# A change to a kernel

A Trainium2 kernel in raw Bass. Each change is traced through the code before it is run; then its result is given, and at the end why.

## The inputs

From the reference program:

~~~python
kernel_name = 'mk_early_fusion_d2_tok_img256_r4_0d98c2'
~~~

The reference program's inputs, by name, type and shape:

~~~text
x: float32 [4, 64, 56, 56]
txt: float32 [4, 32, 64]
L0_tok_W1: float32 [576, 64]
L0_tok_b1: float32 [64]
L0_tok_W2: float32 [64, 576]
L0_tok_b2: float32 [576]
L0_tok_W3: float32 [576, 64]
L0_tok_b3: float32 [64]
L0_attn_edge_index: int32 [2, 16384]
L0_attn_Wq: float32 [64, 64]
L0_attn_bq: float32 [64]
L0_attn_Wk: float32 [64, 64]
L0_attn_bk: float32 [64]
L0_attn_Wv: float32 [64, 64]
L0_attn_bv: float32 [64]
L0_attn_Wo: float32 [64, 64]
L0_attn_bo: float32 [64]
L0_attn_gamma: float32 [64]
L0_attn_beta: float32 [64]
L0_ffn_gate_w: float32 [64, 16]
L0_ffn_gate_b: float32 [16]
L0_ffn_w1: float32 [16, 64, 128]
L0_ffn_b1: float32 [16, 128]
L0_ffn_w2: float32 [16, 128, 64]
L0_ffn_b2: float32 [16, 64]
L0_ffn_gamma: float32 [64]
L0_ffn_beta: float32 [64]
L1_attn_Wq: float32 [64, 64]
L1_attn_Wk: float32 [64, 64]
L1_attn_Wv: float32 [64, 64]
L1_ffn_gate_w: float32 [64, 8]
L1_ffn_gate_b: float32 [8]
L1_ffn_W1: float32 [8, 64, 128]
L1_ffn_b1: float32 [8, 128]
L1_ffn_W2: float32 [8, 128, 64]
L1_ffn_b2: float32 [8, 64]
~~~

## The kernel

This version passes the check below. Parts that the changes do not touch are left out, as marked.

~~~python
from contextlib import ExitStack
import concourse.bass as bass
from concourse import mybir
F32 = mybir.dt.float32
F32R = mybir.dt.float32r
BF16 = mybir.dt.bfloat16
F16 = mybir.dt.float16
I32 = mybir.dt.int32
ALU = mybir.AluOpType
ACT = mybir.ActivationFunctionType
X = mybir.AxisListType.X
P = 128
BANK = 512
START = 1
# ... lines 15 to 34 left out
def build(nc, I, out):
    B, C, IH, IW = I["x"].shape
    TXT = I["txt"].shape[1]
    D = C
    IMG = IH * IW
    N = IMG + TXT
    TPB = -(-N // P)
    LAST = N - (TPB - 1) * P
    NPAD = TPB * P
    T = B * TPB
    NCH = T * P // BANK
    TPC = BANK // P
# ... lines 47 to 62 left out
    for name, n in (("tok_w2", G5 * P), ("a0_q", P), ("a0_k", P), ("a0_v", P), ("a0_o", P), ("f0_g", P),
                    ("f0_w1", E0 * P), ("a1_q", P), ("a1_k", P), ("a1_v", P), ("f1_g", P),
# ... lines 65 to 75 left out
    with ExitStack() as ctx:
        def sb(name, shape, dt=F32, stack=ctx):
            return stack.enter_context(nc.sbuf_tensor(name, shape, dt))
        def sem(name):
            return ctx.enter_context(nc.semaphore(name))
        bank = [ctx.enter_context(nc.psum_tensor(f"bank{i}", [P, BANK], F32)) for i in range(8)]
# ... lines 82 to 89 left out
        ident = sb("ident", [P, P])
# ... lines 91 to 106 left out
        def W(name, i=0, n=P):
            return WS[:, cols[name] + i * P:cols[name] + i * P + n]
        def bcol(name, i=0, lo=0, hi=P):
            return bias[lo:hi, rows[name] + i:rows[name] + i + 1]
# ... lines 111 to 157 left out
        def weights_sync(e):
# ... lines 159 to 174 left out
            for lo in (0, D):
                half = WF[lo:lo + D, :]
# ... lines 177 to 186 left out
                load(tok_w2_raw[lo:lo + D, :], I["L0_tok_W2"])
# ... lines 188 to 213 left out
        def weights_gpsimd(e):
# ... lines 215 to 223 left out
            e.memset(ident[:, :], 0.0).then_inc(ident_set, 1)
            e.wait_ge(ident_set, 2)
            e.affine_select(out=ident[:, :], in_=ident[:, :], compare_op=ALU.not_equal, fill=1.0, base=0,
                            pattern=[[-1, P]], channel_multiplier=1).then_inc(ident_set, 1)
            e.wait_ge(ident_set, 3)
            e.tensor_copy(ident_bf[:, :], ident[:, :]).then_inc(ident_set, 1)
# ... lines 230 to 254 left out
        def weights_scalar(e):
            e.wait_ge(w_loaded, 16 * LOADS[0])
            e.wait_ge(tables_turned, 2)
            for i, name in enumerate(("a1_q", "a1_k", "a1_v")):
                for m in (0, D):
                    c = cols[name] + m
                    e.activation(WF[:, c:c + D], bank[5][:, i * D:(i + 1) * D], ACT.Copy).then_inc(w_sorted, 1)
            for g, pair in enumerate(PAIRS):
                for h, tap in enumerate(pair):
                    if tap is not None:
                        c = cols["tok_w2"] + g * P + h * D
                        e.activation(WF[:, c:c + D], tok_w2_raw[:, :].rearrange("p (c t) -> p t c", t=TAPS)[:, tap, :],
                                     ACT.Copy).then_inc(w_sorted, 1)
            e.wait_ge(w_sorted, 6 + TAPS)
            e.activation(WS[:, :], WF[:, :], ACT.Copy).then_inc(w_rounded, 1)
            e.wait_ge(sel_set, 3)
            e.activation(SEL[:, :, :], sel_f[:, :, :], ACT.Copy).then_inc(w_rounded, 1)
            e.wait_ge(tables_turned, 1)
            e.activation(bias[:, :], bank[4][:, 0:NBIAS], ACT.Copy).then_inc(tables_copied, 1)
# ... lines 274 to 299 left out
        def weights_tensor(e):
# ... lines 301 to 314 left out
            e.transpose(bank[4][:, 0:P], brow[:, :], ident[:, :]).then_inc(tables_turned, 1)
            for i in range(3):
                last = e.transpose(bank[5][:, i * D:(i + 1) * D], wt[:, i, :], ident[0:D, 0:D])
            last.then_inc(tables_turned, 1)
            e.wait_ge(edges_cast, 4)
            e.transpose(bank[6][0:1, 0:P], e_max[:, :], ident[:, :]).then_inc(tables_turned, 1)
# ... lines 321 to 349 left out
        def taps(g, u, j, lo=0, hi=ROWS):
            which, o = GROUP[g]
            o += (j * ROWS + lo) * PW
            n = hi - lo
# ... lines 354 to 357 left out
        def tok_tensor(e):
            with e.Fori(0, TURNS) as i:
# ... lines 360 to 372 left out
                def gate_logits(c):
# ... lines 374 to 376 left out
                    for g in range(G5):
# ... lines 378 to 380 left out
                        e.matmul(b[:, 0:CT], W("tok_w2", g), h1_hi[c % 2][:, :], start=True, stop=False)
                        e.matmul(b[:, 0:CT], W("tok_w2", g), h1_lo[c % 2][:, :], start=False, stop=True).then_inc(t_logit, 1)
# ... lines 383 to 399 left out
                for u in range(UB):
                    for k in range(0, TPB, TPC):
# ... lines 402 to 406 left out
                        for t in range(k, min(k + TPC, TPB)):
                            mm = e.transpose(bank[2 + r % 2][:, (t - k) * P:(t - k + 1) * P],
                                             tokT[u][:, t * P:(t + 1) * P], ident[:, :])
# ... lines 410 to 431 left out
        def tok_vector(e):
# ... lines 433 to 435 left out
            with e.Fori(0, TURNS) as i:
                def split(c):
                    e.wait_ge(t_relu, i * UC + (c + 3))
                    e.wait_ge(t_logit, i * (UC * G5) + max(c - 1, 0) * G5 + START)
                    hi = h1_hi[c % 2]
                    e.tensor_copy(hi[:, :], h1[c % 2][:, :]).then_inc(t_halves, 1)
                    e.wait_ge(t_halves, i * UC + (c + 1))
                    e.tensor_tensor(h1_lo[c % 2][:, :], h1[c % 2][:, :], hi[:, :].bitcast(F32),
# ... lines 444 to 468 left out
                for u in range(UB):
                    for k in range(0, TPB, TPC):
# ... lines 471 to 473 left out
                        n, hi = (TPC, P) if whole else (1, IMG % P)
                        e.tensor_copy(H[0:hi, bass.ds(i * (UB * TPB) + (u * TPB + k), n), :],
                                      bank[2 + r % 2][0:hi, :].rearrange("p (t c) -> p t c", c=P)[:, 0:n, 0:D]
# ... lines 477 to 546 left out
        def double_chunk(e, tr, done, k, tokens, n):
            e.wait_ge(tr["turned"], turned_by(tr, done, max(k + 1 - DUPS, 0)))
            e.activation(tr["dup"][k % DUPS][:, 0:n, :, :], tokens.unsqueeze(2).broadcast_to([P, n, 2, D]),
                         ACT.Copy).then_inc(tr["doubled"], 1)
        def turn_chunk(e, tr, done, k, n):
# ... lines 552 to 554 left out
            for t in range(n):
                mm = e.transpose(tr["banks"][k % nb][:, t * P:(t + 1) * P],
                                 tr["dup"][k % DUPS][:, t, :, :].rearrange("p a d -> p (a d)"), ident[:, :])
            mm.then_inc(tr["turned"], 1)
        def high_chunk(e, tr, done, k, n, hi):
            e.wait_ge(tr["turned"], turned_by(tr, done, k + 1))
            e.activation(hi, tr["banks"][k % len(tr["banks"])][:, 0:n * P], ACT.Copy).then_inc(tr["high"], 1)
        def low_chunk(e, tr, done, k, n, hi, lo):
            e.wait_ge(tr["high"], turned_by(tr, done, k + 1))
            e.tensor_tensor(lo, tr["banks"][k % len(tr["banks"])][:, 0:n * P], hi.bitcast(F32),
                            ALU.subtract).then_inc(tr["low"], 1)
        def product(e, out, weights, hi, lo, start=True, stop=True):
            e.matmul(out, weights, hi, start=start, stop=False)
            return e.matmul(out, weights, lo, start=False, stop=stop)
# ... lines 569 to 573 left out
        def ffn(name, E, w2, kind, into, k, C0, N0, P0, L0, norms):
# ... lines 575 to 615 left out
            def a_tensor(e):
                with e.Fori(0, TURNS_A) as i:
                    for u in range(TURN + 2):
                        if u < TURN:
                            turn_chunk(e, tr, i * TURN, u, TPC)
                        if 1 <= u <= TURN:
# ... lines 622 to 624 left out
                            product(e, bank[3 + v % 2][:, :], W(name + "_g"), XH[v % 2][:, :], XL[v % 2][:, :]).then_inc(g_logit, 1)
                        if u >= 2:
# ... lines 627 to 629 left out
                            for t in range(TPC):
                                mm = e.transpose(bank[5 + v % 2][:, t * P:(t + 1) * P],
                                                 LT[v % 2][:, t * P:(t + 1) * P], ident[:, :])
# ... lines 633 to 662 left out
            def b_vector(e):
# ... lines 664 to 674 left out
                def best(oh, values, top):
                    ch.link(e.tensor_reduce(top, values, X, ALU.max))
                    ch.link(e.tensor_tensor(oh, values, over_e(top), ALU.is_equal))
# ... lines 678 to 737 left out
            def c_tensor(e):
                def turn_tokens(c):
                    e.wait_ge(w_ready, c + C0)
                    e.wait_ge(x_doubled, c + (C0 + 1))
                    for t in range(TPC):
                        mm = e.transpose(bank[6][:, t * P:(t + 1) * P],
                                         x_dup[:, t, :, :].rearrange("p a d -> p (a d)"), ident[:, :])
                    mm.then_inc(x_turned, 1)
                def turn_weights(c, par):
                    e.wait_ge(x_low, c + (C0 + 1))
                    e.wait_ge(ext_ready, c + (C0 + 1))
                    for t in range(TPC):
                        mm = e.transpose(bank[6][:, t * P:(t + 1) * P], ext[par][:, t, :], ident[:, :])
                    mm.then_inc(w_turned, 1)
                def hidden(c, par, x):
# ... lines 753 to 755 left out
                    product(e, bank[r][:, :], W(name + "_w1", x), XH[par][:, :], XL[par][:, :]).then_inc(h_ready, 1)
# ... lines 757 to 772 left out
                def turn_out(c, par):
                    e.wait_ge(y_added, c + C0)
                    e.wait_ge(summed, c * ADDS + (P0 - C0 + ADDS))
                    for t in range(TPC):
                        mm = e.transpose(bank[7][:, t * P:(t + 1) * P], total[par][:, t * P:(t + 1) * P], ident[:, :])
# ... lines 778 to 802 left out
            def copy_spread(e, c, p):
# ... lines 804 to 809 left out
                else:
                    e.activation(wb[p % 2][:, :], bank[2 + p % 2][:, :], ACT.Copy).then_inc(wb_copied, 1)
# ... lines 812 to 836 left out
            def c_scalar(e):
                def weights_in(c, par):
# ... lines 839 to 841 left out
                    e.activation(GS[par][:, :], bank[6][:, :], ACT.Copy).then_inc(w_ready, 1)
                def double(c):
                    e.wait_ge(x_turned, c + C0)
                    e.activation(x_dup[:, :, :, :], tiles(Y, c).unsqueeze(2).broadcast_to([P, TPC, 2, D]),
                                 ACT.Copy).then_inc(x_doubled, 1)
                def high(c, par):
# ... lines 848 to 850 left out
                    e.activation(XH[par][:, :], bank[6][:, :], ACT.Copy).then_inc(x_high, 1)
# ... lines 852 to 937 left out
        SPANS = [(c, min(BANK, NPAD - c)) for c in range(0, NPAD, BANK)]
        NS = len(SPANS)
        LATER = [(c // P, w // P) for c, w in SPANS[1:]]
# ... lines 941 to 956 left out
        def later_tensor(e):
            with e.Fori(0, B // VB) as i:
                for u in range(VT + 3):
                    if u < VT:
                        turn_chunk(e, v_tr, i * VT, u, LATER[u % NV][1])
                    if 1 <= u <= VT:
# ... lines 963 to 966 left out
                        product(e, bank[2 + s % 2][:, 0:w], W("a0_v"), vXH[s % 2][:, 0:w], vXL[s % 2][:, 0:w]
                                ).then_inc(VS["v_ready"], 1)
                    if 2 <= u <= VT + 1:
# ... lines 970 to 973 left out
                        product(e, bank[4 + s % 2][:, 0:w], W("a0_o"), vVH[s % 2][:, 0:w], vVL[s % 2][:, 0:w]
                                ).then_inc(VS["o_ready"], 1)
                    if u >= 3:
# ... lines 977 to 979 left out
                        for t in range(LATER[s % NV][1]):
                            mm = e.transpose(bank[6 + s % 2][:, t * P:(t + 1) * P], vot[s % 2][:, t * P:(t + 1) * P], ident[:, :])
# ... lines 982 to 1047 left out
        a_names = ("vx_set qkv_ready q_biased k_biased v_biased q_high q_low k_high k_low v_turned v_stored "
# ... lines 1049 to 1056 left out
        def a0_tensor(e):
            with e.Fori(0, B) as i:
                turn_chunk(e, a_tr, i, 0, TPC)
                e.wait_ge(a_tr["low"], turned_by(a_tr, i, 1))
                for j, name in enumerate("qkv"):
                    product(e, bank[2 + j][:, :], W("a0_" + name), AH[:, 0:BANK], AL[:, 0:BANK]).then_inc(A["qkv_ready"], 1)
                e.wait_ge(A["v_biased"], i + (1 + START))
                for t in range(TPC):
                    mm = e.transpose(bank[7][:, t * P:(t + 1) * P], vf[:, t * P:(t + 1) * P], ident[:, :])
                mm.then_inc(A["v_turned"], 1)
# ... lines 1067 to 1074 left out
                def turn_probs(n):
# ... lines 1076 to 1079 left out
                    for t in range(TPC):
                        mm = e.transpose(b[:, t * P:(t + 1) * P], prob[n % PR][:, t * P:(t + 1) * P], ident[:, :])
# ... lines 1082 to 1092 left out
                e.wait_ge(A["k_low"], i + (1 + START))
                e.wait_ge(A["vx_set"], 2 + START)
                e.wait_ge(A["v_stored"], i + (1 + START))
# ... lines 1096 to 1104 left out
                for t in range(TPC):
# ... lines 1106 to 1109 left out
                    for g in range(2):
                        mm = e.transpose(bank[t % 2][:, g * P:(g + 1) * P], oT[:, g, t * P:(t + 1) * P], ident[:, :])
                    mm.then_inc(A["o_turned"], 1)
                    if t >= 1:
                        e.wait_ge(A["att_ready"], i * TPC + (t + START))
                        e.transpose(bank[2][:, (t - 1) * P:t * P], att[(t - 1) % 2][:, :, :].rearrange("p a d -> p (a d)"),
                                    ident[:, :]).then_inc(A["att_turned"], 1)
                e.wait_ge(A["att_ready"], i * TPC + (TPC + START))
                e.transpose(bank[2][:, (TPC - 1) * P:BANK], att[(TPC - 1) % 2][:, :, :].rearrange("p a d -> p (a d)"),
                            ident[:, :]).then_inc(A["att_turned"], 1)
                e.wait_ge(A["att_low"], i + (1 + START))
                product(e, bank[3][:, :], W("a0_o"), AH[:, :], AL[:, :]).then_inc(A["w_ready"], 1)
                e.wait_ge(A["w_biased"], i + (1 + START))
                for t in range(TPC):
                    mm = e.transpose(bank[5][:, t * P:(t + 1) * P], ot[:, t * P:(t + 1) * P], ident[:, :])
                mm.then_inc(A["w_turned"], 1)
        def a0_scalar(e):
            with e.Fori(0, B) as i:
# ... lines 1128 to 1130 left out
                e.wait_ge(A["qkv_ready"], i * 3 + (2 + START))
                e.activation(kf[:, :], bank[3][:, :], ACT.Identity, bias=bcol("a0_bk")).then_inc(A["k_biased"], 1)
                e.wait_ge(A["qkv_ready"], i * 3 + (3 + START))
# ... lines 1134 to 1142 left out
                for g in range(2):
                    e.wait_ge(A["o_ready"], i * HEADS + 4 * (g + 1) + START)
                    e.activation(oT[:, g, :], bank[6 + g][:, :], ACT.Copy).then_inc(A["o_copied"], 1)
                e.wait_ge(A["att_turned"], i * TPC + (TPC + START))
                e.activation(AH[:, 0:BANK], bank[2][:, :], ACT.Copy).then_inc(A["att_high"], 1)
                e.wait_ge(A["w_ready"], i + (1 + START))
                e.activation(ot[:, :], bank[3][:, :], ACT.Identity, bias=bcol("a0_bo")).then_inc(A["w_biased"], 1)
        def copy_probs(e, i, n, done):
# ... lines 1151 to 1155 left out
            if done == "p_copied_a":
                e.activation(dst, src, ACT.Copy).then_inc(A[done], 1)
            else:
                e.tensor_copy(dst, src).then_inc(A[done], 1)
        def a0_vector(e):
            with e.Fori(0, B) as i:
                low_chunk(e, a_tr, i, 0, TPC, AH[:, :], AL[:, :])
                e.wait_ge(A["qkv_ready"], i * 3 + (1 + START))
# ... lines 1164 to 1169 left out
                e.tensor_copy(ks[:, :], kf[:, :]).then_inc(A["k_high"], 1)
                e.wait_ge(A["k_high"], i + (1 + START))
                e.tensor_tensor(ks[D:P, :], kf[D:P, :], ks[D:P, :].bitcast(F32), ALU.subtract).then_inc(A["k_low"], 1)
                e.wait_ge(A["vx_set"], 2 + START)
                e.wait_ge(A["v_turned"], i + (1 + START))
                e.tensor_copy(vx[:, :, :, 0:DH], bank[7][:, :].rearrange("p (t c) -> p t c", c=P)[:, :, 0:D]
                              .rearrange("p t (h d) -> p t h d", d=DH)).then_inc(A["v_stored"], 1)
                e.wait_ge(A["k_low"], i + (1 + START))
# ... lines 1178 to 1233 left out
        FS = dict(zip(f_names.split(), A.values()))
# ... lines 1235 to 1244 left out
        def far_tensor(e):
            e.sem_inc(FS["hot_used"], 2)
            with e.Fori(0, TPB) as q:
                with e.Fori(0, E_PER // 2) as j:
                    e.wait_ge(FS["zeroed"], q + (1 + START))
                    for u in range(2):
                        e.wait_ge(FS["hot_ready"], q * SLOTS + j * 2 + (u + 1 + START))
                        for k, (c, w) in enumerate(SPANS):
# ... lines 1253 to 1256 left out
                for k, (c, w) in enumerate(SPANS):
# ... lines 1258 to 1260 left out
                with e.Fori(0, B) as b:
# ... lines 1262 to 1264 left out
                    for m in range(JOBS):
                        n = SPANS[m][1] // P if m < NS else 1
                        e.wait_ge(FS["job_done"], r * JOBS + (m + 1 + START))
                        e.wait_ge(FS["doubled"], r * JOBS + (m + 1 + START))
                        for t in range(n):
                            mm = e.transpose(bank[0][:, t * P:(t + 1) * P],
                                             f_dup[:, t, :, :].rearrange("p a d -> p (a d)"), ident[:, :])
                        mm.then_inc(FS["turned"], 1)
                        e.wait_ge(FS["low"], r * JOBS + (m + 1 + START))
                        mm = product(e, bank[1][:, 0:n * P], W("a0_k" if m < NS else "a0_q"), f_xh[:, 0:n * P], f_xl[:, 0:n * P])
                        if m < NS:
                            for t in range(n):
                                v = bank[2][:, t * D:(t + 1) * D]
                                e.matmul(v, f_xh[:, t * P:(t + 1) * P], W("a0_v", 0, D), start=True, stop=False)
                                mm = e.matmul(v, f_xl[:, t * P:(t + 1) * P], W("a0_v", 0, D), start=False, stop=True)
                        mm.then_inc(FS["projected"], 1)
                    with e.Fori(0, HEADS) as h:
                        u = r * HEADS + h
                        e.wait_ge(FS["kh_ready"], u * 2 + (2 + START))
                        for k, (c, w) in enumerate(SPANS):
# ... lines 1285 to 1288 left out
                        for k, (c, w) in enumerate(SPANS):
                            e.wait_ge(FS["expd"], u * NS + (k + 1 + START))
                            for t in range(w // P):
                                mm = e.transpose(bank[k][:, t * P:(t + 1) * P], f_prob[:, c + t * P:c + (t + 1) * P], ident[:, :])
# ... lines 1293 to 1299 left out
                    e.transpose(bank[0][:, 0:P], f_att[:, :, :].rearrange("p a d -> p (a d)"), ident[:, :]
                                ).then_inc(FS["att_turned"], 1)
                    e.wait_ge(FS["att_low"], r + (1 + START))
                    e.matmul(bank[1][:, 0:D], f_ah[:, :], W("a0_o", 0, D), start=True, stop=False)
                    e.matmul(bank[1][:, 0:D], f_al[:, :], W("a0_o", 0, D), start=False, stop=True).then_inc(FS["out_ready"], 1)
        def far_scalar(e):
            with e.Fori(0, TPB) as q:
                with e.Fori(0, B) as b:
                    r = q * B + b
                    for m in range(JOBS):
                        e.wait_ge(FS["job_done"], r * JOBS + (m + 1 + START))
                        n = SPANS[m][1] // P if m < NS else 1
                        first = b * TPB + m * TPC if m < NS else b * TPB + q
                        e.activation(f_dup[:, 0:n, :, :], Y[:, bass.ds(first, n), :].unsqueeze(2).broadcast_to([P, n, 2, D]),
                                     ACT.Copy).then_inc(FS["doubled"], 1)
                        e.wait_ge(FS["turned"], r * JOBS + (m + 1 + START))
                        e.activation(f_xh[:, 0:n * P], bank[0][:, 0:n * P], ACT.Copy).then_inc(FS["high"], 1)
                    with e.Fori(0, HEADS) as h:
                        u = r * HEADS + h
                        e.wait_ge(FS["max_ready"], u + (1 + START))
                        for k, (c, w) in enumerate(SPANS):
                            e.activation(f_prob[:, c:c + w], bank[k][:, 0:w], ACT.Exp, bias=f_nm[:, NS:NS + 1]
                                         ).then_inc(FS["expd"], 1)
                        for k, (c, w) in enumerate(SPANS):
                            e.wait_ge(FS["p_turned"], u * NS + (k + 1 + START))
                            e.activation(f_prob[:, c:c + w], bank[k][:, 0:w], ACT.Copy).then_inc(FS["copied"], 1)
                    e.wait_ge(FS["att_turned"], r + (1 + START))
                    e.activation(f_ah[:, :], bank[0][:, 0:P], ACT.Copy).then_inc(FS["att_high"], 1)
        def far_vector(e):
# ... lines 1329 to 1331 left out
            for k, (c, w) in enumerate(SPANS):
# ... lines 1333 to 1336 left out
            with e.Fori(0, TPB) as q:
# ... lines 1338 to 1340 left out
                def hot_keys(buf, ids):
                    for k, (c, w) in enumerate(SPANS):
# ... lines 1343 to 1353 left out
                for k, (c, w) in enumerate(SPANS):
                    s.mark(e.tensor_scalar(fmask[:, c:c + w], bank[k][:, 0:w], 0.5, MASKED, ALU.is_lt, ALU.mult))
                s.wait()
                s.link(e.memset(fmask[:, N:NPAD], MASKED))
                s.close()
                e.tensor_scalar(eq[:, :], eq[:, :], float(-P), None, ALU.add)
                e.tensor_scalar(selfk[:, :], selfk[:, :], float(P), None, ALU.add).then_inc(FS["mask_ready"], 1)
                with e.Fori(0, B) as b:
                    r = q * B + b
                    e.wait_ge(FS["mask_ready"], q + (1 + START))
                    s = Chain(e, FS["unit_dve"], START, r, UNIT_LINKS)
                    for m in range(JOBS):
                        n = SPANS[m][1] // P if m < NS else 1
                        w = n * P
                        e.wait_ge(FS["high"], r * JOBS + (m + 1 + START))
                        e.tensor_tensor(f_xl[:, 0:w], bank[0][:, 0:w], f_xh[:, 0:w].bitcast(F32), ALU.subtract
                                        ).then_inc(FS["low"], 1)
                        e.wait_ge(FS["projected"], r * JOBS + (m + 1 + START))
                        if m < NS:
                            c = SPANS[m][0]
                            s.link(e.tensor_scalar(f_kf[:, 0:w], bank[1][:, 0:w], bcol("a0_bk"), None, ALU.add))
                            s.link(e.tensor_copy(f_ks[:, c:c + w], f_kf[:, 0:w]))
                            s.mark(e.tensor_tensor(f_ks[D:P, c:c + w], f_kf[D:P, 0:w], f_ks[D:P, c:c + w].bitcast(F32),
                                                   ALU.subtract))
                            for t in range(n):
                                a = e.tensor_tensor(f_vt[:, m * TPC + t, :, 0:DH],
                                                    bank[2][:, t * D:(t + 1) * D].rearrange("p (h d) -> p h d", d=DH),
                                                    row_bias[:, 0, :].rearrange("p (h d) -> p h d", d=DH), ALU.add)
                            s.link(a)
                        else:
                            s.link(e.tensor_scalar(f_qf[:, :], bank[1][:, 0:P], bcol("a0_bq"), SCALE, ALU.add, ALU.mult))
                            s.link(e.tensor_copy(f_qh[:, :], f_qf[:, :]))
                            s.link(e.tensor_tensor(f_ql[:, :], f_qf[:, :], f_qh[:, :].bitcast(F32), ALU.subtract))
                        e.sem_inc(FS["job_done"], 1)
                    with e.Fori(0, HEADS) as h:
                        u = r * HEADS + h
                        e.tensor_scalar(f_kh[:, :], f_ks[:, :].bitcast(F32), head_rows[:, bass.ds(h, 1)], None, ALU.mult
                                        ).then_inc(FS["kh_ready"], 1)
                        e.tensor_copy(f_vh[:, :, :], f_vt[:, :, bass.ds(h, 1), :].rearrange("p t h d -> p t (h d)")
                                      ).then_inc(FS["kh_ready"], 1)
                        ch = Chain(e, FS["head_dve"], START, u, HEAD_LINKS)
                        for k, (c, w) in enumerate(SPANS):
                            e.wait_ge(FS["scored"], u * NS + (k + 1 + START))
                            a = e.tensor_reduce(f_nm[:, k:k + 1], bank[k][:, 0:w], X, ALU.max, negate=True)
                        ch.link(a)
                        e.tensor_reduce(f_nm[:, NS:NS + 1], f_nm[:, 0:NS], X, ALU.min).then_inc(FS["max_ready"], 1)
                        e.wait_ge(FS["attended"], u + (1 + START))
                        ch.link(e.reciprocal(f_rs[:, :], bank[7][:, DH:DH + 1]))
                        for g in range(2):
                            a = e.tensor_scalar(f_att[:, g, bass.ds(h * DH, DH)], bank[7][:, 0:DH], f_rs[:, :], None, ALU.mult)
                        ch.link(a)
                        ch.close()
                    e.sem_inc(FS["att_ready"], 1)
                    e.wait_ge(FS["att_high"], r + (1 + START))
                    e.tensor_tensor(f_al[:, :], bank[0][:, 0:P], f_ah[:, :].bitcast(F32), ALU.subtract).then_inc(FS["att_low"], 1)
                    e.wait_ge(FS["out_ready"], r + (1 + START))
                    o = far_out[:, bass.ds(b * TPB + q, 1), :].rearrange("p t d -> p (t d)")
                    y = Y[:, bass.ds(b * TPB + q, 1), :].rearrange("p t d -> p (t d)")
                    s.link(e.tensor_tensor(o, y, bank[1][:, 0:D], ALU.add))
                    s.link(e.tensor_tensor(o, o, row_bias[:, 1, :], ALU.add))
                    s.close()
                    e.sem_inc(FS["unit_done"], 1)
            for b in range(B):
                a = e.tensor_copy(rows_of(Y, b), rows_of(far_out, b))
            a.then_inc(FS["zeroed"], 1)
            e.wait_ge(FS["zeroed"], TPB + (1 + START))
        def near_only(e, stage):
            beyond = e.value_load(any_far[0:1, 0:1])
            with e.If(beyond <= 0):
                stage(e)
        def near_or_far(e, near, far_):
            beyond = e.value_load(any_far[0:1, 0:1])
            with e.If(beyond <= 0):
                near(e)
            with e.If(beyond > 0):
                far_(e)
        f0 = ffn("f0", E0, f0_w2, "relu", Y, 0, 0, 0, 0, 0, True)
        ctx_b = ExitStack()
        QH = sb("a1_QH", [P, NPAD], F32R, ctx_b)
        QL = sb("a1_QL", [P, NPAD], F32R, ctx_b)
# ... lines 1434 to 1441 stand in the diff
        vs = [sb(f"a1_vs{j}", [P, NS, D], F32, ctx_b) for j in range(2)]
        oS = sb("a1_oS", [P, 4, BANK], F32, ctx_b)
        nm = [sb(f"a1_nm{j}", [P, NS], F32, ctx_b) for j in range(2)]
        sm = [sb(f"a1_sm{j}", [P, NS], F32, ctx_b) for j in range(2)]
        fc = [sb(f"a1_fc{j}", [P, NS], F32, ctx_b) for j in range(2)]
        tot = [sb(f"a1_tot{j}", [P, 4], F32, ctx_b) for j in range(2)]
        later = sb("a1_later", [P, P], BF16, ctx_b)
        laterf = sb("a1_laterf", [P, BANK], F32, ctx_b)
        first_key = sb("a1_first", [P, 1], F32, ctx_b)
        ctx_b.close()
        b_names = ("set qkv_ready q_scaled k_copied v_copied q_high q_low k_high k_low v_turned v_stored s_ready masked "
                   "max_ready exp_ready min_ready f_ready dve scaled pv_done o_ready o_copied o_turned o_added")
        Z = {n: sem("a1_" + n) for n in b_names.split()}
        MASK_ALL = -1.0e10 / 8.0
        def widths(j):
            if j == 0:
                return [min(BANK, N - c * BANK) for c in range(NS)]
            end = min((j + 1) * P, N)
            return [min(BANK, end - c * BANK) for c in range(j // TPC + 1)]
        first_chunk, at_chunk = [], 0
        for j in range(TPB):
            first_chunk.append(at_chunk)
            at_chunk += len(widths(j))
        CHUNKS = at_chunk
        RS = 4
        SMALL = 4
        def a1_gpsimd(e):
            e.memset(V[:, :, :], 0.0).then_inc(Z["set"], 1)
            e.memset(oS[:, :, :], 0.0).then_inc(Z["set"], 1)
            e.memset(laterf[:, :], 0.0).then_inc(Z["set"], 1)
            e.memset(first_key[:, :], MASKED).then_inc(Z["set"], 1)
            e.wait_ge(Z["set"], 4 + START)
            e.memset(first_key[0:1, :], MASK_ALL).then_inc(Z["set"], 1)
            e.affine_select(out=laterf[:, :], in_=laterf[:, :], compare_op=ALU.is_gt, fill=MASKED, base=0,
                            pattern=[[-1, BANK]], channel_multiplier=1).then_inc(Z["set"], 1)
            e.wait_ge(Z["set"], 6 + START)
            e.tensor_copy(later[:, :], laterf[:, 0:P]).then_inc(Z["set"], 1)
            e.wait_ge(Z["set"], 7 + START)
            e.memset(laterf[0:1, :], MASK_ALL).then_inc(Z["set"], 1)
            with e.Fori(0, B) as i:
                for j in range(TPB):
                    nc_ = len(widths(j))
                    e.wait_ge(Z["pv_done"], i * CHUNKS + (first_chunk[j - 1] if j >= 1 else 0 + START))
                    e.wait_ge(Z["dve"], i * (TPB * SMALL) + (j + 1) * SMALL + START)
                    e.tensor_tensor(vs[j % 2][:, 0:nc_, :], V[:, j, :].unsqueeze(1).broadcast_to([P, nc_, D]),
                                    fc[j % 2][:, 0:nc_].unsqueeze(2).broadcast_to([P, nc_, D]),
                                    ALU.mult).then_inc(Z["scaled"], 1)
        def a1_tensor(e):
            e.wait_ge(Z["set"], 8 + START)
            with e.Fori(0, B) as i:
                def projections(k):
                    c, w = SPANS[k]
# ... lines 1494 to 1516 stand in the diff
                    s = bank[n % RS]
                    e.wait_ge(Z["exp_ready"], i * CHUNKS + max(n + 1 - RS, 0) + START)
                    diagonal = j > 0 and c == len(widths(j)) - 1
                    k = KS[:, j * P:(j + 1) * P]
                    e.matmul(s[:, 0:w], k, QH[:, c * BANK:c * BANK + w], start=True, stop=False)
                    if diagonal:
                        lo = j * P - c * BANK
                        e.matmul(s[:, lo:w], ident_bf[:, :], later[:, 0:w - lo], start=False, stop=False,
                                 skip_group_check=True)
                    mm = e.matmul(s[:, 0:w], k, QL[:, c * BANK:c * BANK + w], start=False, stop=True)
                    mm.then_inc(Z["s_ready"], 1)
                def attend(j):
                    e.wait_ge(Z["scaled"], i * TPB + (j + 1 + START))
                    for c, w in enumerate(widths(j)):
                        n = first_chunk[j] + c
                        r = c % 2
                        mm = e.matmul(bank[4 + c // 2][r * D:(r + 1) * D, 0:w], vs[j % 2][:, c, :], pT[j % PB][:, c, 0:w],
                                      start=(j == 0), stop=(j == TPB - 1), skip_group_check=True)
                        mm.then_inc(Z["pv_done"], 1)
                e.wait_ge(Z["q_low"], i * NS + (NS + START))
                e.wait_ge(Z["k_low"], i * NS + (NS + START))
                e.wait_ge(Z["v_stored"], i * NS + (NS + START))
                for j in range(TPB + 1):
                    ahead = widths(j) if j < TPB else []
                    split = min(len(ahead), RS - 1)
                    for c in range(split):
                        scores(j, c)
                    if j >= 2:
                        attend(j - 2)
                    for c in range(split, len(ahead)):
                        scores(j, c)
                attend(TPB - 1)
                for q in range(4):
                    e.wait_ge(Z["o_added"], i * 4 + max(q - 1, 0) + START)
                    e.wait_ge(Z["o_copied"], i * 4 + (q + 1 + START))
                    for t in range(TPC if q < 3 else 1):
                        mm = e.transpose(bank[q % 2][:, t * P:(t + 1) * P], oS[:, q, t * P:(t + 1) * P], ident[:, :])
                    mm.then_inc(Z["o_turned"], 1)
                e.wait_ge(Z["o_added"], i * 4 + (4 + START))
        def a1_scalar(e):
            with e.Fori(0, B) as i:
                e.wait_ge(Z["s_ready"], i * CHUNKS + START)
                def tokens(k):
                    c, w = SPANS[k]
                    n = w // P
                    double_chunk(e, b_tr, i * NS, k, Y[:, bass.ds(i * TPB + k * TPC, n), :], n)
                    high_chunk(e, b_tr, i * NS, k, n, QH[:, c:c + w])
                tokens(0)
# ... lines 1565 to 1577 stand in the diff
                        p = pT[j % PB][:, c, 0:w]
                        e.wait_ge(Z["max_ready"], i * CHUNKS + (n + 1 + START))
                        if j >= PB:
                            e.wait_ge(Z["pv_done"], i * CHUNKS + (first_chunk[j - PB] + min(c, len(widths(j - PB)) - 1) + 1 + START))
                            if c == 0:
                                e.wait_ge(Z["dve"], i * (TPB * SMALL) + (j - 1) * SMALL + START)
                        src = p if j == 0 else bank[n % RS][:, 0:w]
                        e.activation(p, src, ACT.Exp, bias=nm[j % 2][:, c:c + 1],
                                     accum_out=sm[j % 2][:, c:c + 1]).then_inc(Z["exp_ready"], 1)
                    e.wait_ge(Z["min_ready"], i * TPB + (j + 1 + START))
                    e.wait_ge(Z["scaled"], i * TPB + max(j - 1, 0) + START)
                    nc_ = len(widths(j))
                    e.activation(fc[j % 2][:, 0:nc_], nm[j % 2][:, 0:nc_], ACT.Exp, bias=tot[j % 2][:, 0:1],
                                 scale=-1.0).then_inc(Z["f_ready"], 1)
                for q in range(4):
                    e.wait_ge(Z["pv_done"], i * CHUNKS + (CHUNKS + START))
                    if q < 3:
                        a = e.activation(oS[:, q, :], bank[4 + q][:, :], ACT.Copy)
                    else:
                        a = e.activation(oS[0:D, q, 0:LAST], bank[4 + q][0:D, 0:LAST], ACT.Copy)
                    a.then_inc(Z["o_copied"], 1)
# ... lines 1599 to 1604 stand in the diff
                        c2, w2 = SPANS[k + 1]
                        low_chunk(e, b_tr, i * NS, k + 1, w2 // P, QH[:, c2:c2 + w2], QL[:, c2:c2 + w2])
# ... lines 1607 to 1625 stand in the diff
                    ch = Chain(e, Z["dve"], START + j * SMALL, i, TPB * SMALL)
                    e.wait_ge(Z["f_ready"], i * TPB + (j + 1 + START))
                    ch.link(e.tensor_tensor(sm[r][:, 0:nc_], sm[r][:, 0:nc_], fc[r][:, 0:nc_], ALU.mult))
                    ch.link(e.tensor_reduce(tot[r][:, 1:2], sm[r][:, 0:nc_], X, ALU.add))
                    ch.link(e.reciprocal(tot[r][:, 2:3], tot[r][:, 1:2]))
                    ch.mark(e.tensor_scalar(fc[r][:, 0:nc_], fc[r][:, 0:nc_], tot[r][:, 2:3], None, ALU.mult))
                for j in range(TPB):
                    ws = widths(j)
                    for c, w in enumerate(ws):
                        n = first_chunk[j] + c
                        src = bank[n % RS][:, 0:w]
                        e.wait_ge(Z["s_ready"], i * CHUNKS + (n + 1 + START))
                        if j == 0:
                            src = pT[0][:, c, 0:w]
                            e.wait_ge(Z["pv_done"], i * CHUNKS + START)
                            if c == 0:
                                a = e.tensor_tensor(src, bank[n % RS][:, 0:w], laterf[:, 0:w], ALU.add)
                            else:
                                a = e.tensor_scalar(src, bank[n % RS][:, 0:w], first_key[:, :], None, ALU.add)
                            a.then_inc(Z["masked"], 1)
                            e.wait_ge(Z["masked"], i * NS + (n + 1 + START))
                        e.tensor_reduce(nm[j % 2][:, c:c + 1], src, X, ALU.max, negate=True).then_inc(Z["max_ready"], 1)
                        if j >= 1 and c == min(1, len(ws) - 1):
                            tile_sums(j - 1)
                    e.wait_ge(Z["max_ready"], i * CHUNKS + (first_chunk[j] + len(ws) + START))
                    e.tensor_reduce(tot[j % 2][:, 0:1], nm[j % 2][:, 0:len(ws)], X, ALU.min).then_inc(Z["min_ready"], 1)
                tile_sums(TPB - 1)
                for q in range(4):
                    e.wait_ge(Z["o_turned"], i * 4 + (q + 1 + START))
                    if q < 3:
                        h = H[:, bass.ds(i * TPB + 2 * q * TPC, 2 * TPC), :].rearrange("p (a t) d -> p t a d", a=2)
                        o = bank[q % 2][:, :].rearrange("p (t a d) -> p t a d", a=2, d=D)
                        e.tensor_tensor(h, h, o, ALU.add).then_inc(Z["o_added"], 1)
                    else:
                        h = H[0:LAST, bass.ds(i * TPB + 2 * q * TPC, 1), :].rearrange("p t d -> p (t d)")
                        e.tensor_tensor(h, h, bank[q % 2][0:LAST, 0:D], ALU.add).then_inc(Z["o_added"], 1)
        def started():
            return [t_split, t_logit, t_out, t_turned, t_gated, *t_sems.values(), *VS.values(), *A.values(),
                    *(G[n] for n in ("logit", "lt_biased", "lt_turned", "stored")), *Z.values()]
        stages = [
            (weights_sync, weights_gpsimd, weights_scalar, weights_vector, weights_tensor),
            (tok_sync, tok_gpsimd, tok_scalar, tok_vector, tok_tensor),
        ]
        def norm(k, src, affine=None):
            return (None, (lambda e: norm_gpsimd(e, affine)) if affine is not None else None,
                    lambda e: norm_scalar(e, k), lambda e: norm_vector(e, k, src, affine), None)
        f1 = ffn("f1", E1, f1_w2, "gelu", H, 1, NCH, NCH * E0, NCH * E0 // 2, GATE_LINKS, False)
        stages += [norm(0, H), (None, None, lambda e: near_only(e, later_scalar), lambda e: near_only(e, later_vector),
                                  lambda e: near_only(e, later_tensor)),
                   (None, lambda e: near_or_far(e, a0_gpsimd, far_gpsimd), lambda e: near_or_far(e, a0_scalar, far_scalar),
                    lambda e: near_or_far(e, a0_vector, far_vector), lambda e: near_or_far(e, a0_tensor, far_tensor)),
                   norm(1, Y, 0)]
        stages += [norm(2, H), f0["a"], f0["b"], f0["c"]]
        stages += [(None, a1_gpsimd, a1_scalar, a1_vector, a1_tensor)]
        stages += [norm(3, H), f1["a"], f1["b"], f1["c"]]
        stages = stages[:{1: 2, 2: 6, 3: 10, 4: 11}.get(STAGE, 99)]
        block = ctx.enter_context(nc.Block())
        def run(e, which):
            for k, st in enumerate(stages):
                if st[which] is not None:
                    st[which](e)
                stage_end(e, k + 1)
        @block.sync
        def _(e):
            run(e, 0)
            for b in range(B):
                e.dma_start(out[b, 0:(TPB - 1) * P, :].rearrange("(t p) d -> p t d", p=P),
                            H[:, b * TPB:(b + 1) * TPB - 1, :]).then_inc(stored, 16)
                e.dma_start(out[b, (TPB - 1) * P:N, :], H[0:LAST, (b + 1) * TPB - 1, :]).then_inc(stored, 16)
            e.wait_ge(stored, 2 * B * 16)
        @block.gpsimd
        def _(e):
            run(e, 1)
        @block.scalar
        def _(e):
            run(e, 2)
        @block.vector
        def _(e):
            run(e, 3)
        @block.tensor
# ... lines 1706 to 1730 left out
~~~

## The check

Each version is built for the chip and then run in the instruction-level simulator with its race detector on. The run must end, and the outputs must be finite and agree with the reference within bounds. A version can fail by a data race, a semaphore race, a deadlock, NaN or inf, wrong values, a read of memory that it has not written, or a refusal by the build. The simulator fills memory that was never written with NaN and refuses most reads of bytes that still belong to an earlier tile. The race detector takes semaphore waits and drains, with what follows from them, as order. Queue order serves between TensorE's matmuls and transposes, except in the row-tile case below; on another engine it does not order a compute instruction's write after an earlier compute instruction's read, whatever the distance. It also counts as data races, when nothing orders them, two engines on one PSUM bank and 32-partition quadrant, reads included; two matmuls from different row tiles of one tiling mode into one bank and quadrant; and two Pool instructions in which different Q7 cores both read or both write the same 16 partitions, the cores being counted from each operand's start partition. A wait on an engine's compute instruction covers its earlier compute instructions. Most reads of SBUF or PSUM bytes last written under another tensor's name are refused, padding included.

## Change 1, to the kernel above

~~~diff
--- before.py
+++ after.py
@@ -1434,8 +1434,8 @@
         KS = sb("a1_KS", [P, NPAD], F32R, ctx_b)
         b_tr = turner("a1", ctx_b, [bank[0], bank[1]], B * NS)
         qf1 = [sb(f"a1_qf{j}", [P, BANK], F32, ctx_b) for j in range(2)]
-        kf1 = sb("a1_kf", [P, BANK], F32, ctx_b)
-        vf1 = sb("a1_vf", [P, BANK], F32, ctx_b)
+        kf1 = [sb(f"a1_kf{j}", [P, BANK], F32, ctx_b) for j in range(2)]
+        vf1 = [sb(f"a1_vf{j}", [P, BANK], F32, ctx_b) for j in range(2)]
         V = sb("a1_V", [P, TPB, D], F32, ctx_b)
         PB = 2
         pT = [sb(f"a1_pT{j}", [P, NS, BANK], F32, ctx_b) for j in range(PB)]
@@ -1494,23 +1494,25 @@
                     hi, lo = QH[:, c:c + w], QL[:, c:c + w]
                     e.wait_ge(b_tr["low"], turned_by(b_tr, i * NS, k + 1))
                     e.wait_ge(Z["q_scaled"], i * NS + (k + START))
-                    product(e, bank[2][:, 0:w], W("a1_q"), hi, lo)
+                    product(e, bank[2][:, 0:w], W("a1_q"), hi, lo).then_inc(Z["qkv_ready"], 1)
                     e.wait_ge(Z["k_copied"], i * NS + (k + START))
-                    product(e, bank[3][:, 0:w], W("a1_k"), hi, lo)
+                    product(e, bank[3][:, 0:w], W("a1_k"), hi, lo).then_inc(Z["qkv_ready"], 1)
                     e.wait_ge(Z["v_copied"], i * NS + (k + START))
                     product(e, bank[4][:, 0:w], W("a1_v"), hi, lo).then_inc(Z["qkv_ready"], 1)
                 def values(k):
                     e.wait_ge(Z["v_stored"], i * NS + max(k - 1, 0) + START)
                     e.wait_ge(Z["v_copied"], i * NS + (k + 1 + START))
                     for t in range(SPANS[k][1] // P):
-                        mm = e.transpose(bank[5 + k % 2][:, t * P:(t + 1) * P], vf1[:, t * P:(t + 1) * P], ident[:, :])
+                        mm = e.transpose(bank[5 + k % 2][:, t * P:(t + 1) * P], vf1[k % 2][:, t * P:(t + 1) * P], ident[:, :])
                     mm.then_inc(Z["v_turned"], 1)
                 turn_chunk(e, b_tr, i * NS, 0, SPANS[0][1] // P)
-                for k in range(NS):
+                for k in range(NS + 1):
                     if k + 1 < NS:
                         turn_chunk(e, b_tr, i * NS, k + 1, SPANS[k + 1][1] // P)
-                    projections(k)
-                    values(k)
+                    if k < NS:
+                        projections(k)
+                    if k >= 1:
+                        values(k - 1)
                 def scores(j, c):
                     n = first_chunk[j] + c
                     w = widths(j)[c]
@@ -1565,13 +1567,15 @@
                 for k, (c, w) in enumerate(SPANS):
                     if k + 1 < NS:
                         tokens(k + 1)
-                    e.wait_ge(Z["qkv_ready"], i * NS + (k + 1 + START))
+                    e.wait_ge(Z["qkv_ready"], i * (NS * 3) + (3 * k + 1 + START))
                     e.wait_ge(Z["q_low"], i * NS + max(k - 1, 0) + START)
                     e.activation(qf1[k % 2][:, 0:w], bank[2][:, 0:w], ACT.Copy, scale=1.0 / 8.0).then_inc(Z["q_scaled"], 1)
-                    e.wait_ge(Z["k_low"], i * NS + (k + START))
-                    e.activation(kf1[:, 0:w], bank[3][:, 0:w], ACT.Copy).then_inc(Z["k_copied"], 1)
-                    e.wait_ge(Z["v_turned"], i * NS + (k + START))
-                    e.activation(vf1[:, 0:w], bank[4][:, 0:w], ACT.Copy).then_inc(Z["v_copied"], 1)
+                    e.wait_ge(Z["qkv_ready"], i * (NS * 3) + (3 * k + 2 + START))
+                    e.wait_ge(Z["k_low"], i * NS + max(k - 1, 0) + START)
+                    e.activation(kf1[k % 2][:, 0:w], bank[3][:, 0:w], ACT.Copy).then_inc(Z["k_copied"], 1)
+                    e.wait_ge(Z["qkv_ready"], i * (NS * 3) + (3 * k + 3 + START))
+                    e.wait_ge(Z["v_turned"], i * NS + max(k - 1, 0) + START)
+                    e.activation(vf1[k % 2][:, 0:w], bank[4][:, 0:w], ACT.Copy).then_inc(Z["v_copied"], 1)
                 for j in range(TPB):
                     for c, w in enumerate(widths(j)):
                         n = first_chunk[j] + c
@@ -1599,6 +1603,13 @@
         def a1_vector(e):
             e.wait_ge(Z["set"], 8 + START)
             with e.Fori(0, B) as i:
+                def store_values(k):
+                    e.wait_ge(Z["v_turned"], i * NS + (k + 1 + START))
+                    n = SPANS[k][1] // P
+                    hi = P if k < NS - 1 else LAST
+                    e.tensor_copy(V[0:hi, k * TPC:k * TPC + n, :],
+                                  bank[5 + k % 2][0:hi, :].rearrange("p (t c) -> p t c", c=P)[:, 0:n, 0:D]
+                                  ).then_inc(Z["v_stored"], 1)
                 low_chunk(e, b_tr, i * NS, 0, SPANS[0][1] // P, QH[:, 0:BANK], QL[:, 0:BANK])
                 for k, (c, w) in enumerate(SPANS):
                     if k + 1 < NS:
@@ -1607,19 +1618,16 @@
                     e.wait_ge(Z["q_scaled"], i * NS + (k + 1 + START))
                     e.tensor_copy(QH[:, c:c + w], qf1[k % 2][:, 0:w]).then_inc(Z["q_high"], 1)
                     e.wait_ge(Z["k_copied"], i * NS + (k + 1 + START))
-                    e.tensor_copy(KS[:, c:c + w], kf1[:, 0:w]).then_inc(Z["k_high"], 1)
+                    e.tensor_copy(KS[:, c:c + w], kf1[k % 2][:, 0:w]).then_inc(Z["k_high"], 1)
                     e.wait_ge(Z["q_high"], i * NS + (k + 1 + START))
                     e.tensor_tensor(QL[:, c:c + w], qf1[k % 2][:, 0:w], QH[:, c:c + w].bitcast(F32),
                                     ALU.subtract).then_inc(Z["q_low"], 1)
                     e.wait_ge(Z["k_high"], i * NS + (k + 1 + START))
-                    e.tensor_tensor(KS[D:P, c:c + w], kf1[D:P, 0:w], KS[D:P, c:c + w].bitcast(F32),
+                    e.tensor_tensor(KS[D:P, c:c + w], kf1[k % 2][D:P, 0:w], KS[D:P, c:c + w].bitcast(F32),
                                     ALU.subtract).then_inc(Z["k_low"], 1)
-                    e.wait_ge(Z["v_turned"], i * NS + (k + 1 + START))
-                    n = w // P
-                    hi = P if k < NS - 1 else LAST
-                    e.tensor_copy(V[0:hi, k * TPC:k * TPC + n, :],
-                                  bank[5 + k % 2][0:hi, :].rearrange("p (t c) -> p t c", c=P)[:, 0:n, 0:D]
-                                  ).then_inc(Z["v_stored"], 1)
+                    if k >= 1:
+                        store_values(k - 1)
+                store_values(NS - 1)
                 def tile_sums(j):
                     nc_ = len(widths(j))
                     r = j % 2
~~~

### Trace

1. The diff in order.
- `kf1` and `vf1` become pairs of [P, BANK] F32 buffers, 2 KiB more per partition each.
- `projections(k)`: the q product (bank 2) and k product (bank 3) now also increment `qkv_ready`, so it rises three times per span.
- `values(k)` reads `vf1[k % 2]` into bank 5 + k % 2.
- The tensor loop runs NS + 1 trips: `projections(k)` for k < NS, `values(k - 1)` for k >= 1.
- Scalar: three `qkv_ready` waits, one before each copy. The `k_low` and `v_turned` waits relax from k to max(k-1, 0).
- Vector: `store_values(k)` is split off and runs one span late, with a last call after the loop. `KS` reads use `kf1[k % 2]`.

2. Sizes. The last output group uses tile `2 * q * TPC` at q = 3, which is tile 24, with TPC = 4. This fits TPB = 25, NPAD = 3200 and NS = 7: six spans of 512 and one of 128. Growth is 4 KiB per partition. The allocations around it are partly left out, so no total can be formed.

3. Does the new `qkv_ready` count match its waits? Tensor adds 3 per span, 21 per batch. The scalar waits are `i * (NS * 3) + (3 * k + 1 + START)` and the same with 2 and 3. At i = 0, k = 0 they are 2, 3, 4 with START = 1; at k = 3 they are 11, 12, 13; at k = 6 they are 20, 21, 22. Batch 1 begins at 23. `started()` includes `Z.values()`, consistent with the START offset. Past that offset, the only incrementing engine is TensorE, whose matmuls complete in order. The counts agree.

4. Are the doubled buffers reused too early? At k = 2 scalar writes `kf1[0]` after `k_low` >= 1 + START, so span 0's subtraction, the later reader on Vector, is complete. At k = 2 `vf1[0]` waits `v_turned` >= 1 + START, which is `values(0)`. At k = 6 both waits ask for 5 + START, covering span 4, the previous user of slot 0. At the next batch, `scores` and the later stages start only after `k_low` and `v_stored` reach NS + START. This closes.

5. Can the later `values` calls deadlock? Tensor trip 0: `turn_chunk` 1, `projections(0)`. Trip 1: `turn_chunk` 2, `projections(1)`, `values(0)`, needing `v_copied` 1 + START. Scalar does that copy at k = 0, with its `v_turned` wait at START. Vector at k = 1 runs `low_chunk` 2 and span 1's q and k work before `store_values(0)`, so `projections(1)` and `projections(2)` find `low` raised. At trip 3, `values(2)` wants `v_stored` 1 + START, raised by Vector at its k = 1. At the extra trip 7, `values(6)` wants `v_stored` 5 + START and `v_copied` 7 + START; both come from earlier spans or scalar's last trip. The final `store_values(6)` follows. No cycle appears in the printed lines; the waits inside `turn_chunk` are partly left out.

6. Are the PSUM banks kept apart? Scalar reads bank 2 while TensorE may write bank 3 or 4, which are different banks. Bank 2 is rewritten only after `q_scaled` reaches k + START; banks 3 and 4 have the same guard. Banks 5 and 6 alternate, and `values(k)` waits for `v_stored` covering k - 2, the prior user of that bank. These pairs are ordered.

7. What else did the old single increment protect? The operands of all three products are `hi, lo = QH[:, c:c + w], QL[:, c:c + w]`: the token halves for span k live in the same columns of QH and QL that later receive q. Vector overwrites them:
 - `e.wait_ge(Z["q_scaled"], i * NS + (k + 1 + START))`
 - `e.tensor_copy(QH[:, c:c + w], qf1[k % 2][:, 0:w])`
 Before the change, `q_scaled` followed `qkv_ready`, which was raised only by the v product. So `q_scaled` implied that all three products had finished reading QH and QL.

8. Follow span 0, batch 0, in the new code. TensorE issues the q product into bank 2; its second matmul takes `qkv_ready` to 2. It goes on to the k product into bank 3, reading `QH[:, 0:512]` and `QL[:, 0:512]`, and then the v product into bank 4, reading the same columns. Scalar passes its wait at 2, copies bank 2 to `qf1[0]`, and raises `q_scaled` to 2. Vector, past `low_chunk` 1, passes `q_scaled` >= 2 and writes `QH[:, 0:512]`. Is there a wait between that covers the k and v products? `low_chunk` 1 waits `high`, which rests on `turned` for chunk 1; that `turn_chunk` is issued before `projections(0)`, so it says nothing about the products. The Vector wait on `k_copied` comes after the QH write. Vector waits on neither `v_copied` nor `qkv_ready` there.

9. The matmuls of k and v for span 0 are therefore unordered with the write to QH. QL has the same fault in part: its subtraction follows the `k_copied` wait in Vector's queue, which covers the k product, but nothing covers the v product's reads of `lo`. Span 3 behaves the same in columns 1536 to 2047, and span 6 in its 128 columns. The Trainium skill's overview states that the engines run in parallel and order only through semaphores, so the PE's later matmuls are not held by Scalar's early copy.

10. Could actual timing order them anyway? Between two engines the detector takes only semaphore waits and drains, with what follows from them, as order, so slow Scalar and Vector steps would not close the pair. If the write did land first, the k and v products would also take q values, giving wrong results, but the unordered access is met first.

11. Forecast weighing: counts, slots and PSUM banks hold. The early `q_scaled` releases QH and QL while the k and v products still read them, on every span and every schedule. A data race on QH is forecast.

Verdict before the run: it fails with a data race (chance of passing: 3 in 100).

### Result

The version failed with a data race.

~~~text
RaceCondition: Single-core race (core 0)
WRITE(a1_QH) without proper synchronization with prior op READ(a1_QH) which is PE instruction #4836, but this WRITE is only synchronized with PE instructions through #4833.
Prior Instruction I-11390 :  PE Matmult wait:S[a1_v_copied]>=R[PE_tmp_11381] out=[dt.float32@bank4_set:[[512, 128], [1, 512]]] in=[dt.float32r@a1_QH_set:[[3200, 128], [1, 512]], dt.float32r@WS_set+3584:[[4864, 128], [1, 128]]] start_tensor_calc=True stop_tensor_calc=False tile_size=(128, 128) tile_position=(0, 0) 
Current Instruction I-6898 : DVE TensorCopy wait:S[a1_q_scaled]>=R[DVE_tmp_6895] out=[dt.float32r@a1_QH_set:[[3200, 128], [1, 512]]] in=[dt.float32@a1_qf0_set:[[512, 128], [1, 512]]]  update:S[a1_q_high]++1
~~~

## Trying a fix

Steps 7 to 9 found this. PE #4836, waiting on `a1_v_copied`, is span 0's first v matmul; I-6898 is its `QH` overwrite, covered only through #4833. Vector must await all three products; waiting at that copy protects QL's later write too and keeps scalar's early copies.

~~~diff
--- before.py
+++ after.py
@@ -1617,4 +1617,5 @@
                         low_chunk(e, b_tr, i * NS, k + 1, w2 // P, QH[:, c2:c2 + w2], QL[:, c2:c2 + w2])
                     e.wait_ge(Z["q_scaled"], i * NS + (k + 1 + START))
+                    e.wait_ge(Z["qkv_ready"], i * (NS * 3) + (3 * k + 3 + START))
                     e.tensor_copy(QH[:, c:c + w], qf1[k % 2][:, 0:w]).then_inc(Z["q_high"], 1)
                     e.wait_ge(Z["k_copied"], i * NS + (k + 1 + START))
~~~

The wait, 4 at span 0, 22 at span 6 and 25 at the next batch's span 0, counts the v product, so every read of span k's halves precedes both overwrites. A cycle is the new risk: the v product needs the previous `v_copied` and chunk k's `low`, both produced without this span's QH write. No buffer grows. Left-out waits and a second hidden fault remain, but the printed buffer and bank guards hold. Chance of passing: 90 in 100.

The patched version passed the check.

The run confirms that the wait removes the reported race, with no deadlock or second fault under the check; the patched version was not run on a chip. The patch cures the fault: it orders the operand reads before both overwrites. It gives up any overlap of Vector's `QH` copy, and of the `KS` copy queued behind it, with the v product. The split counts, paired buffers and late `store_values` stay.

## Why change 1 failed

The deciding rule is in the check's text and the Trainium skill's overview: engines run in parallel, and the check takes semaphore waits and drains, with what follows from them, as order, so an overwrite must be ordered in that way after the last read on another engine. In the passing kernel only the v product raised `qkv_ready`; `q_scaled`, and Vector's copy behind it, thus followed all three products. A chip has the same hazard; whether a given run there goes wrong was not tested.

The trace in hindsight. Steps 7 and 8 decided it: they name the v product's QH reads and the copy released by `q_scaled`. The recounts hold: waits of 2, 3, 4 at k = 0 and 20, 21, 22 at k = 6, with batch 1 starting at 23; the message's 3200 columns confirm NPAD. The QL fault of step 9 is real in the code but the message does not name it; the patched version removes it by the same wait, which comes earlier in Vector's queue. The patched version keeps the counts, the paired buffers and the late `store_values`, so its pass shows no fault in them under the check; step 5 rested partly on waits of `turn_chunk` that are not printed. Step 10's wrong values were not observed. Step 11 says too much: the wait on `k_copied` before the `KS` copy covers the k product's reads of QL, as step 9 has it, so on QL only the v product's reads stood open. What is missing on every schedule is the order; the reads need not still be under way each time.

To carry over. When one completion count over several instructions is split so that the first result is consumed sooner, check whether the old count also released operands the later ones still read, above all where the result is written back over those operands.
